# A change to a kernel

A Trainium2 kernel in raw Bass. Each change is traced through the code before it is run; then its result is given, and at the end why.

## The inputs

From the reference program:

~~~python
kernel_name = 'mk_conv_seq_d2_conv_nchw512_r4_6c5825'
~~~

The reference program's inputs, by name, type and shape:

~~~text
x: float32 [32, 128, 32, 32]
L0_conv_gn_w: float32 [128]
L0_conv_gn_b: float32 [128]
L0_conv_qkv_w: float32 [384, 128]
L0_conv_qkv_b: float32 [384]
L0_conv_proj_w: float32 [128, 128]
L0_conv_proj_b: float32 [128]
L1_conv_Wq: float32 [16, 128]
L1_conv_bq: float32 [16]
L1_conv_Wk: float32 [16, 128]
L1_conv_bk: float32 [16]
L1_conv_Wv: float32 [128, 128]
L1_conv_bv: float32 [128]
L1_conv_gamma: float32 [1]
~~~

## The kernel

This version passes the check below. Parts that the changes do not touch are left out, as marked.

~~~python
from contextlib import ExitStack
import math
import concourse.bass as bass
from concourse import mybir
F32 = mybir.dt.float32
F16 = mybir.dt.float16
ALU = mybir.AluOpType
ACT = mybir.ActivationFunctionType
AX = mybir.AxisListType
IMAGES = 32
C = 128
N = 1024
HALF = 512
TILES = N // C
PER_HALF = TILES // 2
CQK = C // 8
GROUP = C // 32
EPS = 1e-5
W_UP = 64.0
P_UP = 4096.0
BN = 6
RING = 4
VW = C + 2
GN_STEPS = 7
ROOT_STEPS = 4
K_SIDE, Q_SIDE = 1, 0
PARTS = (K_SIDE, K_SIDE, Q_SIDE, Q_SIDE)
SCORE = (-1, 12)
EXP = (0, 13)
SWING = (1, 13)
ATTEND = (3, 16)
ADD = (4, 17)
QK_AT = (-5, -4, -3, 0)
GN_AT = (-10, -9)
V_AT = (1, 2)
QK1_AT = (7, 11)
V1_AT = (12, 14)
TURNED = (slice(0, C), slice(C, 2 * C))
FIRST_IT, LAST_IT = -2, IMAGES + 2
class Image:
    def __init__(self, pair, parity):
        self.pair, self.p = pair, parity
        self.n = pair * 2 + parity
    def before(self, d):
        q = self.p - d
        return Image(self.pair + q // 2, q % 2)
    def exists(self):
        return not isinstance(self.n, int) or 0 <= self.n < IMAGES
    def at_least(self, n):
        return not isinstance(self.n, int) or self.n >= n
def whole(it):
    return Image(it // 2, it % 2)
def at(it, k, offset):
    im = it.before(offset // 8)
    return im if k == offset % 8 and im.exists() else None
def tile_at(it, k, offset):
    t = (k - offset) % 8
    im = it.before((offset + t) // 8)
    return (im, t) if im.exists() else None
def every_iteration(body):
    for it in range(FIRST_IT + 1, LAST_IT + 1):
        body(whole(it))
def build(nc, x, gn_w, gn_b, qkv_w, qkv_b, proj_w, proj_b, Wq, bq, Wk, bk, Wv, bv, gamma, out):
    ctx = ExitStack()
    with ctx:
        def sb(name, shape, dt=F32):
            return ctx.enter_context(nc.sbuf_tensor(name, shape, dt))
        def ps(name, shape):
            return ctx.enter_context(nc.psum_tensor(name, shape, F32))
        def sem(name):
            return ctx.enter_context(nc.semaphore(name))
        x_img = x.rearrange("b c h w -> b c (h w)")
        out_img = out.rearrange("b c h w -> b c (h w)")
        ident = sb("ident", [C, C])
        group_mean = sb("group_mean", [C, C])
        w_qkv = sb("w_qkv", [C, 3, C])
        w_proj = sb("w_proj", [C, C])
        w_vproj_t = sb("w_proj_t", [C, C])
        w_head = sb("w_head", [C, 3, C], F16)
        w_tail = sb("w_tail", [C, 3, C], F16)
        w1_qk = sb("w1_qk", [2 * CQK, C])
        w1_qk_t = sb("w1_qk_t", [C, C])
        w1_v = sb("w1_v", [C, C])
        w1_v_t = sb("w1_v_t", [C, C])
        gnw = sb("gnw", [C, 1])
        gnb = sb("gnb", [C, 1])
        b_q = sb("b_q", [C, 1])
        b_k = sb("b_k", [C, 1])
        b_v = sb("b_v", [C, 1])
        b_proj = sb("b_proj", [C, 1])
        bias0 = sb("bias0", [C, 1])
        b1_qk = sb("b1_qk", [C, 1])
        b1_odd = sb("b1_odd", [C, 1])
        odd = sb("odd", [C, 1])
        b1_v = sb("b1_v", [C, 1])
        gam = sb("gam", [C, 1])
        gam_bv = sb("gam_bv", [C, 1])
        x_raw = sb("x_raw", [C, 2, N])
        xb = sb("xb", [C, 2, N])
        stats = sb("stats", [C, 2, BN])
# ... lines 101 to 107 left out
        qk_head = sb("qk_head", [C, 2, 2, N], F16)
        qk_tail = sb("qk_tail", [C, 2, 2, N], F16)
        v_head = sb("v_head", [C, 2, TILES, VW], F16)
        v_tail = sb("v_tail", [C, 2, TILES, C], F16)
        x1 = sb("x1", [C, 2, N])
        x1b = sb("x1b", [C, 2, N])
        qk1 = sb("qk1", [C, 2, 2, N], F16)
        k_odd = sb("k_odd", [C, HALF], F16)
        v1_head = sb("v1_head", [C, 2, TILES, VW], F16)
        v1_tail = sb("v1_tail", [C, 2, TILES, C], F16)
        y = sb("y", [C, 2, HALF])
        prob = sb("prob", [C, 2, N])
        rows = [sb(f"rows{l}", [C, 2, 2, N], F16) for l in range(2)]
        nmax = [sb(f"nmax{l}", [C, TILES]) for l in range(2)]
# ... lines 122 to 125 left out
        scores = [ps(f"scores{l}", [C, N]) for l in range(2)]
        mixed = [ps(f"mixed{l}", [C, HALF]) for l in range(2)]
        bank_t, bank_w = (ps(f"bank_{b}", [C, HALF]) for b in "tw")
        setup_loaded = sem("setup_loaded")
        gn_loaded = sem("gn_loaded")
        waited = sem("waited")
        waited_dve = sem("waited_dve")
        waited_sp = sem("waited_sp")
        zeroed = sem("zeroed")
        consts_made = sem("consts_made")
        setup_pe = sem("setup_pe")
        setup_dve = sem("setup_dve")
        x_loaded = [sem(f"x_loaded{p}") for p in range(2)]
        y_stored = [sem(f"y_stored{h}") for h in range(2)]
        gn_dve = sem("gn_dve")
        gn_pe = sem("gn_pe")
        gn_root = sem("gn_root")
# ... lines 143 to 150 left out
        v_made = sem("v_made")
        v_headed = sem("v_headed")
        v_tailed = sem("v_tailed")
        qk1_made = sem("qk1_made")
        qk1_headed = sem("qk1_headed")
        qk1_tailed = sem("qk1_tailed")
        v1_made = sem("v1_made")
        v1_headed = sem("v1_headed")
        v1_tailed = sem("v1_tailed")
        x1_done = sem("x1_done")
        x1_biased = sem("x1_biased")
        y_done = sem("y_done")
        scored = [sem(f"scored{l}") for l in range(2)]
# ... lines 164 to 168 left out
        turned = [sem(f"turned{l}") for l in range(2)]
        row_headed = [sem(f"row_headed{l}") for l in range(2)]
        row_tailed = [sem(f"row_tailed{l}") for l in range(2)]
        swung = [[sem(f"swung{l}_{r}") for r in range(RING)] for l in range(2)]
        attended = [sem(f"attended{l}") for l in range(2)]
        block = ctx.enter_context(nc.Block())
        N_LOADS = 19
        SETUP_DVE_ALL = 14
        def swings(im, t):
            return im.n * 32 + 16 * (t // RING + 1)
        def two_before(im, t):
            if t >= 2:
                return im, t - 2
            return (im.before(1), t + 6) if im.at_least(1) else None
        @block.sync
        def _(sp):
            col = lambda v: v.rearrange("(p a) -> p a", a=1)
            def load_x(im):
                if im.at_least(2):
                    sp.wait_ge(x_biased, im.n - 1)
                    sp.wait_ge(h32_done, im.n - 1)
                    sp.wait_ge(h_head_done, im.n - 1)
                sp.dma_start(x_raw[:, im.p, :], x_img[im.n]).then_inc(x_loaded[im.p], 16)
            def store_y(im, h):
                sp.wait_ge(y_done, im.n * TILES + PER_HALF * (h + 1))
                sp.dma_start(out_img[im.n, :, h * HALF:(h + 1) * HALF], y[:, h, :]).then_inc(y_stored[h], 16)
            def swing(l, im, t):
                sp.wait_ge(row_tailed[l], im.n * TILES + t + 1)
                sp.sem_inc(waited_sp, 1)
                if t >= RING or im.at_least(1):
                    sp.wait_ge(attended[l], im.n * TILES + t - RING + 1)
                    sp.sem_inc(waited_sp, 1)
                sp.dma_start_transpose(pt[l][:, t % RING, :, :],
                                       rows[l][:, t % 2, :, :].rearrange("p s n -> p (s n)")
                                       ).then_inc(swung[l][t % RING], 16)
            def body(it):
                for k in range(8):
                    if im := at(it, k, -16):
                        load_x(im)
                    if tile := tile_at(it, k, SWING[0]):
                        swing(0, *tile)
                    if im := at(it, k, 22):
                        store_y(im, 0)
                    if im := at(it, k, 26):
                        store_y(im, 1)
                    if tile := tile_at(it, k, SWING[1]):
                        swing(1, *tile)
            load_x(whole(0))
            loads = [(w_qkv[:, j, :], qkv_w[j * C:(j + 1) * C, :]) for j in range(3)]
            loads += [(w_proj[:, :], proj_w), (w1_v[:, :], Wv), (w1_qk[0:CQK, :], Wq),
                      (w1_qk[CQK:2 * CQK, :], Wk)]
            for dst, src in loads:
                sp.dma_start(dst, src).then_inc(setup_loaded, 16)
            sp.wait_ge(zeroed, 1)
            for r, src in ((0, bq), (16, bq), (64, bk), (80, bk), (96, bk), (112, bk)):
                sp.dma_start(b1_qk[r:r + CQK, :], col(src)).then_inc(setup_loaded, 16)
            every_iteration(body)
            for h in range(2):
                sp.wait_ge(y_stored[h], 16 * IMAGES)
        @block.gpsimd
        def _(pool):
            nc.gpsimd.memset(b1_qk[:, :], 0.0).then_inc(zeroed, 1)
            nc.gpsimd.memset(w1_qk_t[:, :], 0.0).then_inc(consts_made, 1)
            nc.gpsimd.memset(ident[:, :], 0.0).then_inc(consts_made, 1)
            nc.gpsimd.memset(group_mean[:, :], 1.0 / GROUP).then_inc(consts_made, 1)
            pool.wait_ge(consts_made, 3)
            nc.gpsimd.affine_select(out=ident[:, :], in_=ident[:, :], compare_op=ALU.not_equal, fill=1.0,
                                    base=0, pattern=[[-1, C]], channel_multiplier=1).then_inc(consts_made, 1)
            gm = group_mean[:, :].rearrange("p (g e) -> p g e", e=GROUP)
            nc.gpsimd.affine_select(out=gm, in_=gm, compare_op=ALU.is_ge, fill=0.0, base=0,
                                    pattern=[[-GROUP, C // GROUP], [0, GROUP]],
                                    channel_multiplier=1).then_inc(consts_made, 1)
            nc.gpsimd.memset(minus_half[:, :], -0.5).then_inc(consts_made, 1)
            pool.wait_ge(consts_made, 6)
            nc.gpsimd.affine_select(out=gm, in_=gm, compare_op=ALU.is_ge, fill=0.0, base=GROUP - 1,
                                    pattern=[[GROUP, C // GROUP], [0, GROUP]],
                                    channel_multiplier=-1).then_inc(consts_made, 1)
            nc.gpsimd.memset(v_head[:, :, :, C:VW], 1.0).then_inc(consts_made, 1)
            nc.gpsimd.memset(v1_head[:, :, :, C:VW], 1.0).then_inc(consts_made, 1)
            nc.gpsimd.memset(qk1[:, :, :, :], 0.0).then_inc(consts_made, 1)
            def stand_apart():
                pool.sem_inc(waited, 1)
            def head_row0(im, t):
                pool.wait_ge(exped[0], im.n * TILES + t + 1)
                stand_apart()
                if early := two_before(im, t):
                    pool.wait_ge(swung[0][early[1] % RING], swings(*early))
                    stand_apart()
                nc.gpsimd.tensor_scalar(rows[0][:, t % 2, 0, :], prob[:, t % 2, :], 1.0, 1.0, ALU.mult,
                                        ALU.mult).then_inc(row_headed[0], 1)
            def tail_row0(im, t):
                pool.wait_ge(row_headed[0], im.n * TILES + t + 1)
                nc.gpsimd.tensor_tensor(rows[0][:, t % 2, 1, :], prob[:, t % 2, :], rows[0][:, t % 2, 0, :],
                                        ALU.subtract).then_inc(row_tailed[0], 1)
            def gn_root_out(im):
                s = im.n * ROOT_STEPS
# ... lines 265 to 279 left out
            def h_full(im):
                pool.wait_ge(gn_root, im.n * ROOT_STEPS + ROOT_STEPS)
                stand_apart()
                nc.gpsimd.tensor_scalar(h32[:, :], x_raw[:, im.p, :], gs[:, 4:5], gs[:, 5:6], ALU.mult,
                                        ALU.add).then_inc(h32_done, 1)
            def h_tail_out(im):
                pool.wait_ge(h_head_done, im.n + 1)
                pool.wait_ge(h32_done, im.n + 1)
                nc.gpsimd.tensor_tensor(h_tail[:, im.p, :], h32[:, :], h_head[:, im.p, :],
                                        ALU.subtract).then_inc(h_tail_done, 1)
            def x_bias(im):
                if isinstance(im.n, int) and im.n == 0:
                    pool.wait_ge(setup_dve, SETUP_DVE_ALL)
                if im.at_least(2):
                    pool.wait_ge(x1_done, im.n * TILES - TILES)
                    stand_apart()
                nc.gpsimd.tensor_scalar(xb[:, im.p, :], x_raw[:, im.p, :], bias0[:, 0:1], 1.0, ALU.add,
                                        ALU.mult).then_inc(x_biased, 1)
            def x1_bias(im):
                pool.wait_ge(x1_done, im.n * TILES + TILES)
                stand_apart()
                if im.at_least(2):
                    pool.wait_ge(y_done, im.n * TILES - TILES)
                    stand_apart()
                nc.gpsimd.tensor_scalar(x1b[:, im.p, :], x1[:, im.p, :], gam_bv[:, 0:1], 1.0,
                                        ALU.add, ALU.mult).then_inc(x1_biased, 1)
            def qk_split(im, j):
                s, h = PARTS[j], j % 2
                part = (slice(None), im.p, s, slice(h * HALF, (h + 1) * HALF))
                pool.wait_ge(qk_out, im.n * 4 + j + 1)
                stand_apart()
                nc.gpsimd.tensor_scalar(qk_head[part], qk32[:, s, h, :], 1.0, 1.0, ALU.mult,
                                        ALU.mult).then_inc(qk_headed, 1)
                pool.wait_ge(qk_headed, im.n * 4 + j + 1)
                nc.gpsimd.tensor_tensor(qk_tail[part], qk32[:, s, h, :], qk_head[part],
                                        ALU.subtract).then_inc(qk_tailed, 1)
            def body(it):
                for k in range(8):
                    if im := at(it, k, -8):
                        gn_root_out(im)
                    if im := at(it, k, -7):
                        h_full(im)
                    if im := at(it, k, -6):
                        h_tail_out(im)
                    if im := at(it, k, 15):
                        x1_bias(im)
                    if im := at(it, k, -5):
                        x_bias(im)
                    for j, offset in enumerate((-4, -3, -2, 1)):
                        if im := at(it, k, offset):
                            qk_split(im, j)
                    if tile := tile_at(it, k, EXP[0]):
                        head_row0(*tile)
                        tail_row0(*tile)
            body(whole(FIRST_IT))
            every_iteration(body)
        @block.scalar
        def _(act):
            col = lambda v: v.rearrange("(p a) -> p a", a=1)
            def exponent0(im, t):
                act.wait_ge(ebiased, im.n * TILES + t + 1)
                if t >= 2 or im.at_least(1):
                    act.wait_ge(row_tailed[0], im.n * TILES + t - 1)
                nc.scalar.activation(prob[:, t % 2, :], scores[0][:, :], ACT.Exp,
                                     bias=ebias[:, t:t + 1], scale=1.0).then_inc(exped[0], 1)
            def exponent1(im, t):
                act.wait_ge(maxed[1], im.n * TILES + t + 1)
                nc.scalar.activation(scores[1][:, :], scores[1][:, :], ACT.Exp,
                                     bias=nmax[1][:, t:t + 1], scale=1.0).then_inc(exped[1], 1)
            def head_row1(im, t):
                if early := two_before(im, t):
                    act.wait_ge(swung[1][early[1] % RING], swings(*early))
                act.wait_ge(exped[1], im.n * TILES + t + 1)
                nc.scalar.activation(rows[1][:, t % 2, 0, :], scores[1][:, :], ACT.Copy,
                                     scale=P_UP).then_inc(row_headed[1], 1)
            def norm(l, im, t):
                act.wait_ge(inverted[l], im.n * TILES + t + 1)
                nc.scalar.activation(normal[l][:, :], mixed[l][:, 0:C], ACT.Copy,
                                     scale=rinv[l][:, t:t + 1]).then_inc(normed[l], 1)
            def qk_copy_out(im, j):
                s, h = PARTS[j], j % 2
                act.wait_ge(qk_made, im.n * 4 + j + 1)
                if im.at_least(1):
                    act.wait_ge(qk_tailed, im.n * 4 + j - 3)
                bias, scale = (b_q, C ** -0.5 / W_UP) if s == Q_SIDE else (b_k, 1.0 / W_UP)
                nc.scalar.activation(qk32[:, s, h, :], bank_t[:, :], ACT.Identity, bias=bias[:, 0:1],
                                     scale=scale).then_inc(qk_out, 1)
            def qk1_head_out(im, h):
                cols = slice(h * HALF, (h + 1) * HALF)
                act.wait_ge(qk1_made, im.n * 2 + h + 1)
                nc.scalar.activation(qk1[0:32, im.p, Q_SIDE, cols], bank_w[0:32, :], ACT.Identity,
                                     bias=b1_qk[0:32, 0:1], scale=1.0).then_inc(qk1_headed, 1)
                nc.scalar.activation(k_odd[64:128, :], bank_w[64:128, :], ACT.Identity,
                                     bias=b1_odd[64:128, 0:1], scale=odd[64:128, 0:1]).then_inc(qk1_headed, 1)
            def h_head_out(im):
                act.wait_ge(gn_root, im.n * ROOT_STEPS + ROOT_STEPS)
                if im.at_least(2):
                    act.wait_ge(v_made, im.n * 2 - 2)
                nc.scalar.activation(h_head[:, im.p, :], x_raw[:, im.p, :], ACT.Identity, bias=gs[:, 5:6],
                                     scale=gs[:, 4:5]).then_inc(h_head_done, 1)
            def v_head_out(im, h):
                act.wait_ge(v_made, im.n * 2 + h + 1)
                nc.scalar.activation(v_head[:, im.p, PER_HALF * h:PER_HALF * (h + 1), 0:C],
                                     bank_w[:, :].rearrange("p (t c) -> p t c", c=C), ACT.Copy,
                                     scale=1.0 / W_UP).then_inc(v_headed, 1)
            def v1_head_out(im, h):
                act.wait_ge(v1_made, im.n * 2 + h + 1)
                nc.scalar.activation(v1_head[:, im.p, PER_HALF * h:PER_HALF * (h + 1), 0:C],
                                     bank_w[:, :].rearrange("p (t c) -> p t c", c=C),
                                     ACT.Copy).then_inc(v1_headed, 1)
            def body(it):
                for k in range(8):
                    if tile := tile_at(it, k, EXP[1]):
                        exponent1(*tile)
                        head_row1(*tile)
                    if tile := tile_at(it, k, EXP[0]):
                        exponent0(*tile)
                    for h in range(2):
                        if im := at(it, k, V_AT[h]):
                            v_head_out(im, h)
                        if im := at(it, k, QK1_AT[h]):
                            qk1_head_out(im, h)
                        if im := at(it, k, V1_AT[h]):
                            v1_head_out(im, h)
                    for j in range(4):
                        if im := at(it, k, QK_AT[j]):
                            qk_copy_out(im, j)
                    if im := at(it, k, -7):
                        h_head_out(im)
                    for l in range(2):
                        if tile := tile_at(it, k, ATTEND[l]):
                            norm(l, *tile)
            act.dma_start(gnw[:, :], col(gn_w)).then_inc(gn_loaded, 16)
            act.dma_start(gnb[:, :], col(gn_b)).then_inc(gn_loaded, 16)
            for dst, src in ((b_q, col(qkv_b[0:C])), (b_k, col(qkv_b[C:2 * C])),
                             (b_v, col(qkv_b[2 * C:3 * C])), (b_proj, col(proj_b)), (b1_v, col(bv)),
                             (gam, col(gamma).partition_broadcast(C))):
                act.dma_start(dst[:, :], src).then_inc(setup_loaded, 16)
            body(whole(FIRST_IT))
            act.wait_ge(setup_loaded, 16 * N_LOADS)
            act.wait_ge(setup_dve, SETUP_DVE_ALL)
            act.wait_ge(consts_made, 10)
            every_iteration(body)
        @block.vector
        def _(dve):
            def row_max(layer, im, t):
                dve.wait_ge(scored[layer], im.n * TILES + t + 1)
                nc.vector.reduce_max(nmax[layer][:, t:t + 1], scores[layer][:, :], AX.X,
                                     negate=True).then_inc(maxed[layer], 1)
            def exp_bias(im, t):
                dve.wait_ge(maxed[0], im.n * TILES + t + 1)
                nc.vector.tensor_scalar(ebias[:, t:t + 1], nmax[0][:, t:t + 1], math.log(P_UP), 1.0,
                                        ALU.add, ALU.mult).then_inc(ebiased, 1)
            def invert(l, im, t):
                dve.wait_ge(attended[l], im.n * TILES + t + 1)
                nc.vector.reciprocal(rinv[l][:, t:t + 1], mixed[l][:, C:C + 1]).then_inc(inverted[l], 1)
            def tail_row1(im, t):
                dve.wait_ge(row_headed[1], im.n * TILES + t + 1)
                nc.vector.scalar_tensor_tensor(out=rows[1][:, t % 2, 1, :], in0=scores[1][:, :], scalar=P_UP,
                                               in1=rows[1][:, t % 2, 0, :], op0=ALU.mult,
                                               op1=ALU.subtract).then_inc(row_tailed[1], 1)
            def x1_out(im, t):
                cols = slice(t * C, (t + 1) * C)
                if t == 0:
                    dve.wait_ge(x_biased, im.n + 1)
                    if im.at_least(2):
                        dve.wait_ge(x1_biased, im.n - 1)
                nc.vector.tensor_tensor(x1[:, im.p, cols], bank_t[:, TURNED[0]], xb[:, im.p, cols],
                                        ALU.add).then_inc(x1_done, 1)
            def y_out(im, t):
                h, cols = t // PER_HALF, slice(t * C, (t + 1) * C)
                if t == 0:
                    dve.wait_ge(x1_biased, im.n + 1)
                if t % PER_HALF == 0 and im.at_least(1):
                    dve.wait_ge(y_stored[h], im.n * 16)
                nc.vector.tensor_tensor(y[:, h, (t % PER_HALF) * C:(t % PER_HALF + 1) * C], bank_t[:, TURNED[1]],
                                        x1b[:, im.p, cols], ALU.add).then_inc(y_done, 1)
# ... lines 457 to 464 left out
            def gn_second(im):
# ... lines 466 to 470 left out
                mean = bank_t[:, 0:1]
                nc.vector.tensor_copy(gs[:, 0:1], mean).then_inc(gn_dve, 1)
                nc.vector.tensor_tensor(gs[:, 1:2], mv[:, 0:1], mean, ALU.subtract).then_inc(gn_dve, 1)
                dve.wait_ge(gn_dve, s + 5)
                nc.vector.tensor_scalar(gs[:, 2:3], gs[:, 1:2], gs[:, 1:2], mv[:, 1:2],
                                        ALU.mult, ALU.add).then_inc(gn_dve, 1)
            def gn_third(im):
                dve.wait_ge(gn_pe, im.n * 2 + 2)
                nc.vector.tensor_scalar(gs[:, 6:7], bank_t[:, 1:2], EPS, 1.0, ALU.add,
                                        ALU.mult).then_inc(gn_dve, 1)
            def qk1_tail_out(im, h):
                cols = slice(h * HALF, (h + 1) * HALF)
                dve.wait_ge(qk1_headed, im.n * 4 + h * 2 + 1)
                nc.vector.scalar_tensor_tensor(out=qk1[32:64, im.p, Q_SIDE, cols], in0=bank_w[0:32, :],
                                               scalar=b1_qk[0:32, 0:1], in1=qk1[0:32, im.p, Q_SIDE, cols],
                                               op0=ALU.add, op1=ALU.subtract)
                dve.wait_ge(qk1_headed, im.n * 4 + h * 2 + 2)
                nc.vector.scalar_tensor_tensor(out=qk1[0:64, im.p, K_SIDE, cols], in0=bank_w[64:128, :],
                                               scalar=b1_qk[64:128, 0:1], in1=k_odd[64:128, :], op0=ALU.add,
                                               op1=ALU.subtract).then_inc(qk1_tailed, 1)
            def v_tail_out(im, h):
                dve.wait_ge(v_headed, im.n * 2 + h + 1)
                ts = slice(PER_HALF * h, PER_HALF * (h + 1))
                nc.vector.scalar_tensor_tensor(out=v_tail[:, im.p, ts, :],
                                               in0=bank_w[:, :].rearrange("p (t c) -> p t c", c=C),
                                               scalar=1.0 / W_UP, in1=v_head[:, im.p, ts, 0:C], op0=ALU.mult,
                                               op1=ALU.subtract).then_inc(v_tailed, 1)
            def v1_tail_out(im, h):
                dve.wait_ge(v1_headed, im.n * 2 + h + 1)
                ts = slice(PER_HALF * h, PER_HALF * (h + 1))
                nc.vector.tensor_tensor(v1_tail[:, im.p, ts, :], bank_w[:, :].rearrange("p (t c) -> p t c", c=C),
                                        v1_head[:, im.p, ts, 0:C], ALU.subtract).then_inc(v1_tailed, 1)
            def setup():
                dve.wait_ge(setup_loaded, 16 * N_LOADS)
                for j in range(2):
                    dve.wait_ge(setup_pe, 4)
                    nc.vector.tensor_scalar(w_head[:, j, :], scores[0][:, j * C:(j + 1) * C], W_UP, 1.0,
                                            ALU.mult, ALU.mult).then_inc(setup_dve, 1)
                    dve.wait_ge(setup_dve, 2 * j + 1)
                    nc.vector.scalar_tensor_tensor(out=w_tail[:, j, :], in0=scores[0][:, j * C:(j + 1) * C],
                                                   scalar=W_UP, in1=w_head[:, j, :], op0=ALU.mult,
                                                   op1=ALU.subtract).then_inc(setup_dve, 1)
                nc.vector.tensor_scalar(b_q[:, :], b_q[:, :], C ** -0.5, 1.0, ALU.mult,
                                        ALU.mult).then_inc(setup_dve, 1)
                nc.vector.tensor_copy(w_vproj_t[:, :], scores[0][:, 2 * C:3 * C]).then_inc(setup_dve, 1)
                nc.vector.tensor_scalar(w1_v_t[:, :], scores[0][:, 3 * C:4 * C], gam[:, 0:1], 1.0, ALU.mult,
                                        ALU.mult).then_inc(setup_dve, 1)
                dve.wait_ge(setup_pe, 5)
                dve.wait_ge(consts_made, 10)
                for r, s in ((0, 0), (16, 0), (64, 1), (80, 1), (96, 1), (112, 1)):
                    done = nc.vector.tensor_copy(w1_qk_t[:, r:r + CQK], scores[1][:, s * CQK:(s + 1) * CQK])
                done.then_inc(setup_dve, 1)
                nc.vector.tensor_reduce(odd[:, :], ident[:, :].rearrange("p (g e) -> p g e", e=32)[:, :, 16:32],
                                        AX.XY, ALU.add).then_inc(setup_dve, 1)
                dve.wait_ge(setup_dve, 9)
                nc.vector.tensor_tensor(b1_odd[:, :], odd[:, :], b1_qk[:, :], ALU.mult).then_inc(setup_dve, 1)
                dve.wait_ge(setup_pe, 6)
                nc.vector.tensor_scalar(w_head[:, 2, :], scores[1][:, 2 * C:3 * C], W_UP, 1.0,
                                        ALU.mult, ALU.mult).then_inc(setup_dve, 1)
                dve.wait_ge(setup_dve, 11)
                nc.vector.scalar_tensor_tensor(out=w_tail[:, 2, :], in0=scores[1][:, 2 * C:3 * C],
                                               scalar=W_UP, in1=w_head[:, 2, :], op0=ALU.mult,
                                               op1=ALU.subtract).then_inc(setup_dve, 1)
                dve.wait_ge(setup_pe, 7)
                nc.vector.tensor_tensor(bias0[:, :], scores[1][:, C:C + 1], b_proj[:, :],
                                        ALU.add).then_inc(setup_dve, 1)
                nc.vector.tensor_tensor(gam_bv[:, :], gam[:, :], b1_v[:, :], ALU.mult).then_inc(setup_dve, 1)
            def body(it):
                for k in range(8):
                    if tile := tile_at(it, k, EXP[1]):
                        row_max(1, *tile)
                    if tile := tile_at(it, k, EXP[0]):
                        row_max(0, *tile)
                        exp_bias(*tile)
                    for l in range(2):
                        if tile := tile_at(it, k, ADD[l]):
                            dve.wait_ge(turned[l], tile[0].n * TILES + tile[1] + 1)
                    if tile := tile_at(it, k, ADD[0]):
                        x1_out(*tile)
                    if tile := tile_at(it, k, ADD[1]):
                        y_out(*tile)
                    if tile := tile_at(it, k, EXP[1]):
                        tail_row1(*tile)
                    for l in range(2):
                        if tile := tile_at(it, k, ATTEND[l]):
                            invert(l, *tile)
                    for h in range(2):
                        if im := at(it, k, V_AT[h]):
                            v_tail_out(im, h)
                        if im := at(it, k, QK1_AT[h]):
                            qk1_tail_out(im, h)
                        if im := at(it, k, V1_AT[h]):
                            v1_tail_out(im, h)
                        if im := at(it, k, -12 + h):
                            gn_first(im, h)
                    if im := at(it, k, GN_AT[0]):
                        gn_second(im)
                    if im := at(it, k, GN_AT[1]):
                        gn_third(im)
# ... lines 570 to 573 left out
        def _(pe):
            mm = nc.tensor.matmul
            def split_product(dst, a_head, a_tail, b_head, b_tail, start=True, stop=True):
                mm(dst, a_head, b_head, start=start, stop=False)
                mm(dst, a_head, b_tail, start=False, stop=False)
                return mm(dst, a_tail, b_head, start=False, stop=stop)
            def score0(im, t, h):
                if h == 0:
                    if t or im.at_least(1):
                        pe.wait_ge(exped[0], im.n * TILES + t)
                    if t in (0, 4):
                        pe.wait_ge(qk_tailed, im.n * 4 + (3 if t == 0 else 4))
                ns, cols = slice(t * C, (t + 1) * C), slice(h * HALF, (h + 1) * HALF)
                done = split_product(scores[0][:, cols],
                                     qk_head[:, im.p, Q_SIDE, ns], qk_tail[:, im.p, Q_SIDE, ns],
                                     qk_head[:, im.p, K_SIDE, cols], qk_tail[:, im.p, K_SIDE, cols])
                if h == 1:
                    done.then_inc(scored[0], 1)
            def score1(im, t):
                if t or im.at_least(1):
                    pe.wait_ge(row_tailed[1], im.n * TILES + t)
                if t == 0:
                    pe.wait_ge(qk1_tailed, im.n * 2 + 2)
                ns = slice(t * C, (t + 1) * C)
                for h in range(2):
                    cols = slice(h * HALF, (h + 1) * HALF)
                    done = mm(scores[1][:, cols], qk1[:, im.p, Q_SIDE, ns], qk1[:, im.p, K_SIDE, cols],
                              start=True, stop=True)
                done.then_inc(scored[1], 1)
            def attend(l, im, t):
                r = t % RING
                vh, vt = ((v_head, v_tail), (v1_head, v1_tail))[l]
                pe.wait_ge(swung[l][r], swings(im, t))
                if t == 0:
                    pe.wait_ge((v_tailed, v1_tailed)[l], im.n * 2 + 2)
                if t or im.at_least(1):
                    pe.wait_ge(normed[l], im.n * TILES + t)
                for m in range(TILES):
                    head, tail = pt[l][:, r, m, :], pt[l][:, r, TILES + m, :]
                    mm(mixed[l][:, 0:C + 1], head, vh[:, im.p, m, 0:C + 1], start=(m == 0), stop=False)
                    mm(mixed[l][:, 0:C], head, vt[:, im.p, m, :], start=False, stop=False)
                    done = mm(mixed[l][:, 0:C + 1], tail, vh[:, im.p, m, 0:C + 1], start=False,
                              stop=(m == TILES - 1))
                done.then_inc(attended[l], 1)
            def adds_done(it, k, offsets):
                for l, done in enumerate((x1_done, y_done)):
                    if tile := tile_at(it, k, offsets[l] + 1):
                        pe.wait_ge(done, tile[0].n * TILES + tile[1] + 1)
            def evicted_here(it, k):
                for j, offset in enumerate(QK_AT):
                    if im := at(it, k, offset):
                        pe.wait_ge(qk_out, im.n * 4 + j + 1)
                for step, offset in enumerate(GN_AT):
                    if im := at(it, k, offset):
                        pe.wait_ge(gn_dve, im.n * GN_STEPS + 6 + step)
            def back(l, im, t):
                pe.wait_ge(normed[l], im.n * TILES + t + 1)
                nc.tensor.transpose(bank_t[:, TURNED[l]], normal[l][:, :], ident[:, :]).then_inc(turned[l], 1)
# ... lines 632 to 644 left out
            def v_project(im, h):
                if h == 1:
                    pe.wait_ge(v_tailed, im.n * 2 + 1)
                elif im.at_least(1):
                    pe.wait_ge(qk1_tailed, im.n * 2 - 1)
                for j in range(PER_HALF):
                    ns = slice((PER_HALF * h + j) * C, (PER_HALF * h + j + 1) * C)
                    done = split_product(bank_w[:, j * C:(j + 1) * C], h_head[:, im.p, ns],
                                         h_tail[:, im.p, ns], w_head[:, 2, :], w_tail[:, 2, :])
                done.then_inc(v_made, 1)
            def qk1_project(im, h):
                pe.wait_ge(x1_done, im.n * TILES + PER_HALF * (h + 1))
                if h == 1 and im.before(-1).exists():
                    pe.wait_ge(v_tailed, im.n * 2 + 4)
                elif h == 1:
                    pe.wait_ge(qk1_tailed, im.n * 2 + 1)
                elif im.at_least(1):
                    pe.wait_ge(v1_tailed, im.n * 2)
                else:
                    pe.wait_ge(v_tailed, 2)
                mm(bank_w[:, :], w1_qk_t[:, :], x1[:, im.p, h * HALF:(h + 1) * HALF],
                   start=True, stop=True).then_inc(qk1_made, 1)
            def v1_project(im, h):
                if h == 0:
                    pe.wait_ge(qk1_tailed, im.n * 2 + 2)
                else:
                    pe.wait_ge(v1_tailed, im.n * 2 + 1)
                for j in range(PER_HALF):
                    ns = slice((PER_HALF * h + j) * C, (PER_HALF * h + j + 1) * C)
                    done = mm(bank_w[:, j * C:(j + 1) * C], x1[:, im.p, ns], w1_v_t[:, :],
                              start=True, stop=True)
                done.then_inc(v1_made, 1)
            def gn_product(im, step):
                if step == 0:
                    if im.at_least(1):
                        pe.wait_ge(qk_out, im.n * 4 - 1)
                    else:
                        pe.wait_ge(consts_made, 7)
                    pe.wait_ge(gn_dve, im.n * GN_STEPS + 3)
                    src = mv[:, 0:1]
                else:
                    pe.wait_ge(gn_dve, im.n * GN_STEPS + 6)
                    src = gs[:, 2:3]
                mm(bank_t[:, step:step + 1], group_mean[:, :], src, start=True,
                   stop=True).then_inc(gn_pe, 1)
            def setup():
                pe.wait_ge(setup_loaded, 16 * N_LOADS)
                for j in range(2):
                    nc.tensor.transpose(scores[0][:, j * C:(j + 1) * C], w_qkv[:, j, :],
                                        ident[:, :]).then_inc(setup_pe, 1)
                nc.tensor.transpose(scores[0][:, 2 * C:3 * C], w_proj[:, :], ident[:, :]).then_inc(setup_pe, 1)
                nc.tensor.transpose(scores[0][:, 3 * C:4 * C], w1_v[:, :], ident[:, :]).then_inc(setup_pe, 1)
                nc.tensor.transpose(scores[1][:, 0:2 * CQK], w1_qk[:, :],
                                    ident[0:2 * CQK, 0:2 * CQK]).then_inc(setup_pe, 1)
                pe.wait_ge(setup_dve, 10)
                mm(scores[1][:, 2 * C:3 * C], w_qkv[:, 2, :], w_vproj_t[:, :], start=True,
                   stop=True).then_inc(setup_pe, 1)
                pe.wait_ge(setup_dve, 12)
                mm(scores[1][:, C:C + 1], w_vproj_t[:, :], b_v[:, :], start=True, stop=True).then_inc(setup_pe, 1)
                pe.wait_ge(setup_dve, SETUP_DVE_ALL)
                pe.wait_ge(consts_made, 10)
            def body(it):
                for k in range(8):
                    for l in range(2):
                        if tile := tile_at(it, k, ATTEND[l]):
                            attend(l, *tile)
                    for h in range(2):
                        if im := at(it, k, V_AT[h]):
                            v_project(im, h)
                        if im := at(it, k, QK1_AT[h]):
                            qk1_project(im, h)
                        if im := at(it, k, V1_AT[h]):
                            v1_project(im, h)
                    adds_done(it, k, ATTEND)
                    for j in range(4):
                        if im := at(it, k, QK_AT[j]):
                            qk_project(im, j)
                    for step in range(2):
                        if im := at(it, k, GN_AT[step]):
                            gn_product(im, step)
                    here = tile_at(it, k, SCORE[0])
                    if here:
                        score0(*here, 0)
                    if tile := tile_at(it, k, SCORE[1]):
                        score1(*tile)
                    if here:
                        score0(*here, 1)
                    evicted_here(it, k)
                    for l in range(2):
                        if tile := tile_at(it, k, ATTEND[l]):
                            back(l, *tile)
# ... lines 736 to 738 left out
_INS = ['x', 'L0_conv_gn_w', 'L0_conv_gn_b', 'L0_conv_qkv_w', 'L0_conv_qkv_b', 'L0_conv_proj_w',
        'L0_conv_proj_b', 'L1_conv_Wq', 'L1_conv_bq', 'L1_conv_Wk', 'L1_conv_bk', 'L1_conv_Wv',
        'L1_conv_bv', 'L1_conv_gamma']
def kernel(**inputs):
# ... lines 743 to 748 left out
    for name in _INS:
        a = _np.ascontiguousarray(inputs[name])
        arrays[f"in_{name}_dram"] = a
        args.append(nc.dram_tensor(f"in_{name}_dram", a.shape, _mybir.dt.from_np(a.dtype), kind="ExternalInput").ap())
    out = nc.dram_tensor("out_dram", inputs['x'].shape, _mybir.dt.float32, kind="ExternalOutput").ap()
# ... lines 754 to 757 left out
~~~

## The check

Each version is built for the chip and then run in the instruction-level simulator with its race detector on. The run must end, and the outputs must be finite and agree with the reference within bounds. A version can fail by a data race, a semaphore race, a deadlock, NaN or inf, wrong values, a read of memory that it has not written, or a refusal by the build. The simulator fills memory that was never written with NaN and refuses most reads of bytes that still belong to an earlier tile.

## Change 1, to the kernel above

~~~diff
--- before.py
+++ after.py
@@ -79,7 +79,7 @@
         w_head = sb("w_head", [C, 3, C], F16)
         w_tail = sb("w_tail", [C, 3, C], F16)
         w1_qk = sb("w1_qk", [2 * CQK, C])
-        w1_qk_t = sb("w1_qk_t", [C, C])
+        w1_qk_t = sb("w1_qk_t", [C, 2, C])
         w1_v = sb("w1_v", [C, C])
         w1_v_t = sb("w1_v_t", [C, C])
         gnw = sb("gnw", [C, 1])
@@ -89,9 +89,10 @@
         b_v = sb("b_v", [C, 1])
         b_proj = sb("b_proj", [C, 1])
         bias0 = sb("bias0", [C, 1])
-        b1_qk = sb("b1_qk", [C, 1])
-        b1_odd = sb("b1_odd", [C, 1])
-        odd = sb("odd", [C, 1])
+        b1_qk = sb("b1_qk", [C, 2])
+        b1_masked = sb("b1_masked", [C, 2])
+        masks = sb("masks", [C, 2])
+        mask_parts = sb("mask_parts", [C, 4])
         b1_v = sb("b1_v", [C, 1])
         gam = sb("gam", [C, 1])
         gam_bv = sb("gam_bv", [C, 1])
@@ -111,8 +112,8 @@
         v_tail = sb("v_tail", [C, 2, TILES, C], F16)
         x1 = sb("x1", [C, 2, N])
         x1b = sb("x1b", [C, 2, N])
-        qk1 = sb("qk1", [C, 2, 2, N], F16)
-        k_odd = sb("k_odd", [C, HALF], F16)
+        qk1 = sb("qk1", [C, 2, 3, HALF], F16)
+        qk1_masked = sb("qk1_masked", [C, HALF], F16)
         v1_head = sb("v1_head", [C, 2, TILES, VW], F16)
         v1_tail = sb("v1_tail", [C, 2, TILES, C], F16)
         y = sb("y", [C, 2, HALF])
@@ -131,7 +132,6 @@
         waited = sem("waited")
         waited_dve = sem("waited_dve")
         waited_sp = sem("waited_sp")
-        zeroed = sem("zeroed")
         consts_made = sem("consts_made")
         setup_pe = sem("setup_pe")
         setup_dve = sem("setup_dve")
@@ -154,6 +154,7 @@
         qk1_made = sem("qk1_made")
         qk1_headed = sem("qk1_headed")
         qk1_tailed = sem("qk1_tailed")
+        qk1_copied = sem("qk1_copied")
         v1_made = sem("v1_made")
         v1_headed = sem("v1_headed")
         v1_tailed = sem("v1_tailed")
@@ -172,8 +173,8 @@
         swung = [[sem(f"swung{l}_{r}") for r in range(RING)] for l in range(2)]
         attended = [sem(f"attended{l}") for l in range(2)]
         block = ctx.enter_context(nc.Block())
-        N_LOADS = 19
-        SETUP_DVE_ALL = 14
+        N_LOADS = 29
+        SETUP_DVE_ALL = 20
         def swings(im, t):
             return im.n * 32 + 16 * (t // RING + 1)
         def two_before(im, t):
@@ -219,19 +220,18 @@
                       (w1_qk[CQK:2 * CQK, :], Wk)]
             for dst, src in loads:
                 sp.dma_start(dst, src).then_inc(setup_loaded, 16)
-            sp.wait_ge(zeroed, 1)
-            for r, src in ((0, bq), (16, bq), (64, bk), (80, bk), (96, bk), (112, bk)):
-                sp.dma_start(b1_qk[r:r + CQK, :], col(src)).then_inc(setup_loaded, 16)
+            for h in range(2):
+                for r in range(8):
+                    src = bk if (r < 4) == (h == 0) else bq
+                    sp.dma_start(b1_qk[r * CQK:(r + 1) * CQK, h:h + 1], col(src)).then_inc(setup_loaded, 16)
             every_iteration(body)
             for h in range(2):
                 sp.wait_ge(y_stored[h], 16 * IMAGES)
         @block.gpsimd
         def _(pool):
-            nc.gpsimd.memset(b1_qk[:, :], 0.0).then_inc(zeroed, 1)
-            nc.gpsimd.memset(w1_qk_t[:, :], 0.0).then_inc(consts_made, 1)
             nc.gpsimd.memset(ident[:, :], 0.0).then_inc(consts_made, 1)
             nc.gpsimd.memset(group_mean[:, :], 1.0 / GROUP).then_inc(consts_made, 1)
-            pool.wait_ge(consts_made, 3)
+            pool.wait_ge(consts_made, 2)
             nc.gpsimd.affine_select(out=ident[:, :], in_=ident[:, :], compare_op=ALU.not_equal, fill=1.0,
                                     base=0, pattern=[[-1, C]], channel_multiplier=1).then_inc(consts_made, 1)
             gm = group_mean[:, :].rearrange("p (g e) -> p g e", e=GROUP)
@@ -239,13 +239,12 @@
                                     pattern=[[-GROUP, C // GROUP], [0, GROUP]],
                                     channel_multiplier=1).then_inc(consts_made, 1)
             nc.gpsimd.memset(minus_half[:, :], -0.5).then_inc(consts_made, 1)
-            pool.wait_ge(consts_made, 6)
+            pool.wait_ge(consts_made, 5)
             nc.gpsimd.affine_select(out=gm, in_=gm, compare_op=ALU.is_ge, fill=0.0, base=GROUP - 1,
                                     pattern=[[GROUP, C // GROUP], [0, GROUP]],
                                     channel_multiplier=-1).then_inc(consts_made, 1)
             nc.gpsimd.memset(v_head[:, :, :, C:VW], 1.0).then_inc(consts_made, 1)
             nc.gpsimd.memset(v1_head[:, :, :, C:VW], 1.0).then_inc(consts_made, 1)
-            nc.gpsimd.memset(qk1[:, :, :, :], 0.0).then_inc(consts_made, 1)
             def stand_apart():
                 pool.sem_inc(waited, 1)
             def head_row0(im, t):
@@ -364,13 +363,15 @@
                 bias, scale = (b_q, C ** -0.5 / W_UP) if s == Q_SIDE else (b_k, 1.0 / W_UP)
                 nc.scalar.activation(qk32[:, s, h, :], bank_t[:, :], ACT.Identity, bias=bias[:, 0:1],
                                      scale=scale).then_inc(qk_out, 1)
-            def qk1_head_out(im, h):
-                cols = slice(h * HALF, (h + 1) * HALF)
+            def qk1_mask_out(im, h):
                 act.wait_ge(qk1_made, im.n * 2 + h + 1)
-                nc.scalar.activation(qk1[0:32, im.p, Q_SIDE, cols], bank_w[0:32, :], ACT.Identity,
-                                     bias=b1_qk[0:32, 0:1], scale=1.0).then_inc(qk1_headed, 1)
-                nc.scalar.activation(k_odd[64:128, :], bank_w[64:128, :], ACT.Identity,
-                                     bias=b1_odd[64:128, 0:1], scale=odd[64:128, 0:1]).then_inc(qk1_headed, 1)
+                nc.scalar.activation(qk1_masked[:, :], bank_w[:, :], ACT.Identity, bias=b1_masked[:, h:h + 1],
+                                     scale=masks[:, h:h + 1]).then_inc(qk1_headed, 1)
+            def qk1_copy(im, h):
+                act.wait_ge(qk1_tailed, im.n * 2 + h + 1)
+                queries, copy = ((slice(64, 128), slice(0, 64)), (slice(0, 64), slice(64, 128)))[h]
+                nc.scalar.activation(qk1[copy, im.p, 2, :], qk1[queries, im.p, h, :],
+                                     ACT.Copy).then_inc(qk1_copied, 1)
             def h_head_out(im):
                 act.wait_ge(gn_root, im.n * ROOT_STEPS + ROOT_STEPS)
                 if im.at_least(2):
@@ -389,6 +390,9 @@
                                      ACT.Copy).then_inc(v1_headed, 1)
             def body(it):
                 for k in range(8):
+                    for h in range(2):
+                        if im := at(it, k, QK1_AT[h] + 1):
+                            qk1_copy(im, h)
                     if tile := tile_at(it, k, EXP[1]):
                         exponent1(*tile)
                         head_row1(*tile)
@@ -398,7 +402,7 @@
                         if im := at(it, k, V_AT[h]):
                             v_head_out(im, h)
                         if im := at(it, k, QK1_AT[h]):
-                            qk1_head_out(im, h)
+                            qk1_mask_out(im, h)
                         if im := at(it, k, V1_AT[h]):
                             v1_head_out(im, h)
                     for j in range(4):
@@ -418,7 +422,7 @@
             body(whole(FIRST_IT))
             act.wait_ge(setup_loaded, 16 * N_LOADS)
             act.wait_ge(setup_dve, SETUP_DVE_ALL)
-            act.wait_ge(consts_made, 10)
+            act.wait_ge(consts_made, 8)
             every_iteration(body)
         @block.vector
         def _(dve):
@@ -479,14 +483,9 @@
                 nc.vector.tensor_scalar(gs[:, 6:7], bank_t[:, 1:2], EPS, 1.0, ALU.add,
                                         ALU.mult).then_inc(gn_dve, 1)
             def qk1_tail_out(im, h):
-                cols = slice(h * HALF, (h + 1) * HALF)
-                dve.wait_ge(qk1_headed, im.n * 4 + h * 2 + 1)
-                nc.vector.scalar_tensor_tensor(out=qk1[32:64, im.p, Q_SIDE, cols], in0=bank_w[0:32, :],
-                                               scalar=b1_qk[0:32, 0:1], in1=qk1[0:32, im.p, Q_SIDE, cols],
-                                               op0=ALU.add, op1=ALU.subtract)
-                dve.wait_ge(qk1_headed, im.n * 4 + h * 2 + 2)
-                nc.vector.scalar_tensor_tensor(out=qk1[0:64, im.p, K_SIDE, cols], in0=bank_w[64:128, :],
-                                               scalar=b1_qk[64:128, 0:1], in1=k_odd[64:128, :], op0=ALU.add,
+                dve.wait_ge(qk1_headed, im.n * 2 + h + 1)
+                nc.vector.scalar_tensor_tensor(out=qk1[:, im.p, h, :], in0=bank_w[:, :], scalar=b1_qk[:, h:h + 1],
+                                               in1=qk1_masked[:, :], op0=ALU.add,
                                                op1=ALU.subtract).then_inc(qk1_tailed, 1)
             def v_tail_out(im, h):
                 dve.wait_ge(v_headed, im.n * 2 + h + 1)
@@ -516,18 +515,30 @@
                 nc.vector.tensor_scalar(w1_v_t[:, :], scores[0][:, 3 * C:4 * C], gam[:, 0:1], 1.0, ALU.mult,
                                         ALU.mult).then_inc(setup_dve, 1)
                 dve.wait_ge(setup_pe, 5)
-                dve.wait_ge(consts_made, 10)
-                for r, s in ((0, 0), (16, 0), (64, 1), (80, 1), (96, 1), (112, 1)):
-                    done = nc.vector.tensor_copy(w1_qk_t[:, r:r + CQK], scores[1][:, s * CQK:(s + 1) * CQK])
+                dve.wait_ge(consts_made, 8)
+                for h in range(2):
+                    for r in range(8):
+                        src = CQK if (r < 4) == (h == 0) else 0
+                        done = nc.vector.tensor_copy(w1_qk_t[:, h, r * CQK:(r + 1) * CQK],
+                                                     scores[1][:, src:src + CQK])
                 done.then_inc(setup_dve, 1)
-                nc.vector.tensor_reduce(odd[:, :], ident[:, :].rearrange("p (g e) -> p g e", e=32)[:, :, 16:32],
-                                        AX.XY, ALU.add).then_inc(setup_dve, 1)
-                dve.wait_ge(setup_dve, 9)
-                nc.vector.tensor_tensor(b1_odd[:, :], odd[:, :], b1_qk[:, :], ALU.mult).then_inc(setup_dve, 1)
+                low, high = ident[:, 0:64], ident[:, 64:128]
+                odd = lambda v: v.rearrange("p (g e) -> p g e", e=32)[:, :, CQK:2 * CQK]
+                for j, cells in enumerate((odd(low), high[:, 32:64], low[:, 32:64], odd(high))):
+                    axes = AX.XY if j in (0, 3) else AX.X
+                    nc.vector.tensor_reduce(mask_parts[:, j:j + 1], cells, axes, ALU.add).then_inc(setup_dve, 1)
+                dve.wait_ge(setup_dve, 12)
+                for h in range(2):
+                    nc.vector.tensor_tensor(masks[:, h:h + 1], mask_parts[:, 2 * h:2 * h + 1],
+                                            mask_parts[:, 2 * h + 1:2 * h + 2], ALU.add).then_inc(setup_dve, 1)
+                dve.wait_ge(setup_dve, 14)
+                for h in range(2):
+                    nc.vector.tensor_tensor(b1_masked[:, h:h + 1], masks[:, h:h + 1], b1_qk[:, h:h + 1],
+                                            ALU.mult).then_inc(setup_dve, 1)
                 dve.wait_ge(setup_pe, 6)
                 nc.vector.tensor_scalar(w_head[:, 2, :], scores[1][:, 2 * C:3 * C], W_UP, 1.0,
                                         ALU.mult, ALU.mult).then_inc(setup_dve, 1)
-                dve.wait_ge(setup_dve, 11)
+                dve.wait_ge(setup_dve, 17)
                 nc.vector.scalar_tensor_tensor(out=w_tail[:, 2, :], in0=scores[1][:, 2 * C:3 * C],
                                                scalar=W_UP, in1=w_head[:, 2, :], op0=ALU.mult,
                                                op1=ALU.subtract).then_inc(setup_dve, 1)
@@ -593,12 +604,12 @@
                 if t or im.at_least(1):
                     pe.wait_ge(row_tailed[1], im.n * TILES + t)
                 if t == 0:
-                    pe.wait_ge(qk1_tailed, im.n * 2 + 2)
-                ns = slice(t * C, (t + 1) * C)
-                for h in range(2):
-                    cols = slice(h * HALF, (h + 1) * HALF)
-                    done = mm(scores[1][:, cols], qk1[:, im.p, Q_SIDE, ns], qk1[:, im.p, K_SIDE, cols],
-                              start=True, stop=True)
+                    pe.wait_ge(qk1_copied, im.n * 2 + 2)
+                half, ns = t // PER_HALF, slice((t % PER_HALF) * C, (t % PER_HALF + 1) * C)
+                for h, low in enumerate((slice(0, 64), slice(64, 128))):
+                    queries = half if h != half else 2
+                    done = mm(scores[1][:, h * HALF:(h + 1) * HALF], qk1[low, im.p, queries, ns],
+                              qk1[low, im.p, h, :], start=True, stop=True)
                 done.then_inc(scored[1], 1)
             def attend(l, im, t):
                 r = t % RING
@@ -662,7 +673,7 @@
                     pe.wait_ge(v1_tailed, im.n * 2)
                 else:
                     pe.wait_ge(v_tailed, 2)
-                mm(bank_w[:, :], w1_qk_t[:, :], x1[:, im.p, h * HALF:(h + 1) * HALF],
+                mm(bank_w[:, :], w1_qk_t[:, h, :], x1[:, im.p, h * HALF:(h + 1) * HALF],
                    start=True, stop=True).then_inc(qk1_made, 1)
             def v1_project(im, h):
                 if h == 0:
@@ -679,7 +690,7 @@
                     if im.at_least(1):
                         pe.wait_ge(qk_out, im.n * 4 - 1)
                     else:
-                        pe.wait_ge(consts_made, 7)
+                        pe.wait_ge(consts_made, 6)
                     pe.wait_ge(gn_dve, im.n * GN_STEPS + 3)
                     src = mv[:, 0:1]
                 else:
@@ -696,13 +707,13 @@
                 nc.tensor.transpose(scores[0][:, 3 * C:4 * C], w1_v[:, :], ident[:, :]).then_inc(setup_pe, 1)
                 nc.tensor.transpose(scores[1][:, 0:2 * CQK], w1_qk[:, :],
                                     ident[0:2 * CQK, 0:2 * CQK]).then_inc(setup_pe, 1)
-                pe.wait_ge(setup_dve, 10)
+                pe.wait_ge(setup_dve, 8)
                 mm(scores[1][:, 2 * C:3 * C], w_qkv[:, 2, :], w_vproj_t[:, :], start=True,
                    stop=True).then_inc(setup_pe, 1)
-                pe.wait_ge(setup_dve, 12)
+                pe.wait_ge(setup_dve, 18)
                 mm(scores[1][:, C:C + 1], w_vproj_t[:, :], b_v[:, :], start=True, stop=True).then_inc(setup_pe, 1)
                 pe.wait_ge(setup_dve, SETUP_DVE_ALL)
-                pe.wait_ge(consts_made, 10)
+                pe.wait_ge(consts_made, 8)
             def body(it):
                 for k in range(8):
                     for l in range(2):
~~~

### Trace

1. Hunks in order.
- `w1_qk_t` becomes [C,2,C]; `b1_qk` [C,2]; `b1_odd` and `odd` give way to `b1_masked`, `masks`, `mask_parts`.
- `qk1` becomes [C,2,3,HALF]; `k_odd` becomes `qk1_masked`.
- `zeroed` goes, `qk1_copied` comes; N_LOADS 29, SETUP_DVE_ALL 20.
- SP: sixteen bias loads, no `zeroed` wait. Pool: three memsets go, waits are renumbered.
- ACT: one masked copy per half, plus `qk1_copy` one slot later; consts wait 8.
- DVE: one full-height tail op; setup makes 16 copies, 4 reductions, 2 adds, 2 products.
- PE: `score1` uses 64-row operands and waits `qk1_copied`; `qk1_project` uses slice h; setup waits become 8 and 18, consts waits 6 and 8.

2. Loads. SP issues 3+1+1+2 = 7 weights and 2*8 = 16 biases; ACT issues 6 to `setup_loaded`. 7+16+6 = 29, so `16 * N_LOADS` = 464 needs every increment, and no partial sum of DMA completions can pass it. Are all `b1_qk` bytes written without the memset? For each h, r = 0..7 covers partitions 0:128. The sixteen destinations are disjoint, so removing `zeroed` removes only the order against a memset that is gone.

3. Pool counts. ident 1, group_mean 2, wait 2; selects 3 and 4, minus_half 5, wait 5; last select 6, v_head 7, v1_head 8. The second group_mean select needs the first, increment 4, covered by 5. `gn_product` needs group_mean, covered by 6. The waits for 8 can be met. `gn_root_out` and `gn_first` are partly left out, so nothing is claimed about their lines.

4. PE's setup transposes read `ident` with no consts wait before them inside `setup`. Was `zeroed` carrying that order? It followed only the b1_qk memset, issued before the ident memset, so it never covered ident. The call order of `setup` is in lines left out. In the first body, `at(-2, 6, -10)` gives image 0, where `gn_product` waits `consts_made` 6; that covers ident if the body comes first. The removal changes nothing here.

5. DVE setup counts: head/tail for j = 0,1 give 4; b_q 5; w_vproj_t 6; w1_v_t 7; last of 16 copies 8; reductions 9..12; masks 13, 14; products 15, 16; w_head 17; w_tail 18; bias0 19; gam_bv 20. Waits: 12 before the adds read `mask_parts`, 14 before the products read `masks`, 17 before w_tail reads w_head, 20 for all. Each matches its producer.

6. PE overwrites columns of scores[1] bank 0 after `wait_ge(setup_dve, 8)`. Is DVE still reading that bank? The sixteen copies are its readers and only the last increments. The Trainium skill's PSUM page calls VectorE's queue strict FIFO, and the Vector page says a next op does not start until the pipe empties, so 8 follows all sixteen. The reductions, adds and products after that touch only SBUF. DVE's next PSUM read follows `setup_pe` 6. The bias product waits 18, after both reads of columns 2C:3C. No bank collision.

7. Weight values. The transpose puts Wq in columns 0:16 and Wk in 16:32. For h=0, r<4 gives src = 16, so partitions 0:64 of the product are K and 64:128 are Q. For h=1, r<4 gives src 0 (Q) and r>=4 gives K. The bias choice uses the same expression. `w1_qk_t` is full at 16 blocks per partition row, so the dropped memset leaves no unwritten byte; PE waits 20 first.

8. Masks. `odd(low)` selects ident columns 16:32 and 48:64, so part 0 is 1 on those partitions; `high[:, 32:64]` marks 96:128. Column 0 is K odd groups plus Q's upper 32. Column 1 is `low[:, 32:64]` (Q tails) plus `odd(high)`, 80:96 and 112:128. The two parts never overlap, so masks are 0 or 1. XY fits the 3-D view and X the 2-D slice.

9. Values in qk1. Unmasked rows get fp16(v+b), heads; masked rows get v+b minus its fp16 rounding, tails. K blocks are h,t,h,t and Q blocks h,h,t,t: all four products, as before.

10. score1 selection. t=0: half 0. h=0 uses rows 0:64, slot 2 for queries and slot 0 for keys; `qk1_copy(im,0)` moved rows 64:128 of slot 0 to rows 0:64 of slot 2. h=1 uses rows 64:128, query slot 0 (native Q) and key slot 1 (K). t=5: half 1, ns 128:256; h=0 takes slot 1 rows 0:64, native Q, against slot 0 keys; h=1 takes slot 2 rows 64:128, copied from slot 1 rows 0:64. t=7 takes ns 384:512, inside 512. All correct, and every slot-2 byte is written.

11. Legality. Both matmul operands start at the same partition, 0 or 64, with 64 rows. The two row tiles may run together; do they share a bank? h=0 writes scores[1] columns 0:512 and h=1 512:1024, separate 2 KiB banks. Neighbouring `score0` calls write scores[0]. The TensorE page has matmuls ending in program order, so the one increment on h=1 covers h=0. The next `score1` waits `row_tailed[1]`. The ACT copy shifts 64 partitions between quadrant-aligned starts. The tail op has one PSUM tensor; its SBUF tensor and scalar start at partition 0.

12. Read after write. DVE waits headed 2n+h+1, one increment per ACT mask op. ACT's copy waits tailed 2n+h+1. PE waits copied 2n+2: image 0 needs 2, image 16 needs 34, image 31 needs 64, and the total is 64. The native slots are covered through the copy's own wait on tailed.

13. Reuse of `qk1_masked`. Half 1's ACT write follows `qk1_made`, which follows v_tailed 2n+4: image n+1's V tails at offsets 9 and 10, behind half 0's tail at 7 on DVE. For image 31, `qk1_tailed` 63 does it directly. Next image, h=0: v1_tailed, offset 14, is behind tail 11. Closed.

14. Reuse of qk1 by parity. Image n-2's last score1 is at 19-16 = 3 relative to n; PE's projection for n is at 7, in program order. DVE and ACT writes follow made, then headed, then tailed. The old copies precede the new mask op on ACT. Slot 2's halves use disjoint partitions.

15. Cycle? ACT at 12 opens with `qk1_copy(im,1)`, needing DVE's tail at 11. DVE through 11 needs PE at 11 or before and ACT's norm, heads and mask up to 11, none behind the copy. PE's score1 at 12 needs that copy; ACT reaches it before `exponent1` of 12. The offset-8 copy needs only DVE's 7. The last copy is at it=32, k=4, inside the range. No cycle.

16. No fault emerges. The riskiest new access is PE's read of slot 2, written by ACT across partitions; `pe.wait_ge(qk1_copied, im.n * 2 + 2)` closes it, and PE order before the next `qk1_made` closes its reuse. The remaining risk lies in the left-out lines and the 64-row operands. The forecast is a pass.

Verdict before the run: it passes the check (chance of passing: 88 in 100).

### Result

The version passed the check. It also gave the right result on a Trainium2 chip.

## Why change 1 passed

A near version failed with a data race:

~~~text
RaceCondition: Serialization hazard (Pool instruction with Q7 core 4 reading SBUF partitions 64-79 then Pool instruction with Q7 core 0 reading SBUF partitions 64-79): the earlier instruction is Pool instruction #61 and engine Pool is only synchronized with Pool instructions through #60 when the current instruction issues; two Q7 cores both reading, or both writing, the same 16 SBUF partitions at the same time can corrupt data and hang the Pool engine (seen on trn2 hardware). Make the Pool engine wait for the earlier instruction's completion before it issues the current one.
Earlier instruction:
[cut]
~~~

From that version to this one:

~~~diff
--- before.py
+++ after.py
@@ -303,10 +303,4 @@
                 nc.gpsimd.tensor_scalar(x1b[:, im.p, :], x1[:, im.p, :], gam_bv[:, 0:1], 1.0,
                                         ALU.add, ALU.mult).then_inc(x1_biased, 1)
-            def qk1_copy(im, h):
-                pool.wait_ge(qk1_tailed, im.n * 2 + h + 1)
-                stand_apart()
-                queries, copy = ((slice(64, 128), slice(0, 64)), (slice(0, 64), slice(64, 128)))[h]
-                nc.gpsimd.tensor_scalar(qk1[copy, im.p, 2, :], qk1[queries, im.p, h, :], 1.0, 1.0, ALU.mult,
-                                        ALU.mult).then_inc(qk1_copied, 1)
             def qk_split(im, j):
                 s, h = PARTS[j], j % 2
@@ -334,7 +328,4 @@
                         if im := at(it, k, offset):
                             qk_split(im, j)
-                    for h in range(2):
-                        if im := at(it, k, QK1_AT[h] + 1):
-                            qk1_copy(im, h)
                     if tile := tile_at(it, k, EXP[0]):
                         head_row0(*tile)
@@ -377,4 +368,9 @@
                 nc.scalar.activation(qk1_masked[:, :], bank_w[:, :], ACT.Identity, bias=b1_masked[:, h:h + 1],
                                      scale=masks[:, h:h + 1]).then_inc(qk1_headed, 1)
+            def qk1_copy(im, h):
+                act.wait_ge(qk1_tailed, im.n * 2 + h + 1)
+                queries, copy = ((slice(64, 128), slice(0, 64)), (slice(0, 64), slice(64, 128)))[h]
+                nc.scalar.activation(qk1[copy, im.p, 2, :], qk1[queries, im.p, h, :],
+                                     ACT.Copy).then_inc(qk1_copied, 1)
             def h_head_out(im):
                 act.wait_ge(gn_root, im.n * ROOT_STEPS + ROOT_STEPS)
@@ -395,4 +391,7 @@
             def body(it):
                 for k in range(8):
+                    for h in range(2):
+                        if im := at(it, k, QK1_AT[h] + 1):
+                            qk1_copy(im, h)
                     if tile := tile_at(it, k, EXP[1]):
                         exponent1(*tile)
~~~

The change adds a copy that moves queries by 64 partitions. It could most easily have broken in the choice of engine. In the near version `qk1_copy` was a Pool `tensor_scalar` that read `qk1[queries, im.p, h, :]`. For h = 0 that operand starts at partition 64.

By the settled rule, Pool's Q7 cores count from the operand's start, so core 0 reads 64-79. In a full-height Pool instruction starting at 0, core 4 reads those partitions. The message reports exactly this: core 4, then core 0, with Pool synchronized only through #60 when #61 should be complete. It does not name either instruction by code line. The later one is the h = 0 copy: no other printed Pool input starts at partition 64, and moving `qk1_copy` off Pool is all that the passing version changes. #61 is likely an earlier full-height Pool instruction.

`pool.wait_ge(qk1_tailed, im.n * 2 + h + 1)` shows DVE's tail complete, not Pool's previous instruction. `stand_apart()` only increments `waited`.

The passing version issues `nc.scalar.activation(qk1[copy, im.p, 2, :], qk1[queries, im.p, h, :], ACT.Copy)`, which uses no Q7 core. The printed full-height Pool compute instructions start at partition 0, so each core keeps its own 16 partitions. `act.wait_ge(qk1_tailed, im.n * 2 + h + 1)` orders the copy after its producer, and `pe.wait_ge(qk1_copied, im.n * 2 + 2)` orders the consumer.

The trace in hindsight. The forecast was right. Step 12 decides the data order and step 11 the legality of the shifted ACT copy. No step asks what the shift would need on Pool, the point the near version's failure shows.

One step is false in part. Step 6 says "a next op does not start until the pipe empties"; the Vector page adds that a next op that is not held starts earlier. Its conclusion rests on the strict FIFO queue instead.

Step 15's list of what DVE needs leaves out Pool's `x_biased` and `x1_biased` and SP's `y_stored`; the pass settles that no deadlock arises. Step 4 rests on the unprinted call order of `setup`. The results on simulator and chip also settle the doubt over the 64-row operands.

To carry over. A wait on another engine's semaphore supplies this only if it implies that completion.
